# Zero-filling the unused rows of the layer-0 message log by DMA instead of masking them after the load, with the scheduling changes that go with it

A Trainium2 kernel in Tile, reviewed for correctness before it was run.

## The reference

~~~python
import numpy as np
import jax
import jax.numpy as jnp
def _softmax(x, axis=-1):
    return jax.nn.softmax(x, axis=axis)
def _gelu(x):
    return jax.nn.gelu(x, approximate=True)
def _silu(x):
    return jax.nn.silu(x)
def _sigmoid(x):
    return jax.nn.sigmoid(x)
def _layernorm(x, axis=-1, eps=1e-05):
    m = jnp.mean(x, axis=axis, keepdims=True)
    v = jnp.var(x, axis=axis, keepdims=True)
    return (x - m) / jnp.sqrt(v + eps)
def _scatter_add(tgt, idx, src, axis=0):
    return tgt.at[idx].add(src)
def _segment_sum(src, seg, n):
    return jax.ops.segment_sum(src, seg, n)
kernel_name = 'mk_gnn_resnorm_d2_gnn_r8_fe4812'
def setup_inputs(seed: int=0):
    np.random.seed(seed)
    _w = jnp.asarray
    def _rec_inputs():
        import jax
        import jax.numpy as jnp
        _gk = jax.random.key(seed)
        x = -0.0002117 + 1 * jax.random.normal(jax.random.fold_in(_gk, 1), (12500, 256), jnp.float32)
        src = jax.random.randint(jax.random.fold_in(_gk, 2), (200000,), 0, 12500, jnp.int32)
        dst = jax.random.randint(jax.random.fold_in(_gk, 3), (200000,), 0, 12500, jnp.int32)
        _o = jnp.argsort(dst, stable=True)
        src = src[_o]
        dst = dst[_o]
        edge_weight = jax.random.uniform(jax.random.fold_in(_gk, 13), (200000,), jnp.float32, 0.0, 1)
        return (x, src, dst, edge_weight)
    x, src, dst, edge_weight = _rec_inputs()
    def _L0_gnn_setup():
        import jax, jax.numpy as jnp
        import numpy as np
        N = 12500
        E = 200000
        DIN = 256
        DOUT = 128
        H = 4
        DH = DOUT // H
        ORDER = 1
        EPS = 1e-09
        NEG_SLOPE = 0.2
        def _leaky(x):
            return jnp.where(x >= 0, x, NEG_SLOPE * x)
        key = jax.random.key(seed)
        ks = jax.random.split(key, 8)
        feat_in = jax.random.normal(ks[0], (N, DIN), jnp.float32)
        row = jax.random.randint(ks[1], (E,), 0, N)
        col = jax.random.randint(ks[2], (E,), 0, N)
        adj_vals = jax.random.uniform(ks[3], (E,), jnp.float32)
        W = jax.random.normal(ks[4], (ORDER + 1, H, DIN, DH), jnp.float32) * 0.05
        b = jnp.zeros((ORDER + 1, H, DH), jnp.float32)
        att = jax.random.normal(ks[5], (ORDER, H, 2 * DH), jnp.float32) * 0.05
        scale = jnp.ones((ORDER + 1, H, DH), jnp.float32)
        offset = jnp.zeros((ORDER + 1, H, DH), jnp.float32)
        return {'feat_in': feat_in, 'row': row, 'col': col, 'adj_vals': adj_vals, 'W': W, 'b': b, 'att': att, 'scale': scale, 'offset': offset}
    _L0_gnn_all = _L0_gnn_setup()
    _L0_gnn_in = {k: v for k, v in _L0_gnn_all.items() if k in ('W', 'b', 'att', 'scale', 'offset')}
    del _L0_gnn_all
    def _L1_gnn_setup():
        import jax, jax.numpy as jnp
        import numpy as np
        N_NODES = 1250
        N_EDGES = 40000
        IN_DIM = 256
        OUT_DIM = 256
        LN_EPS = 1e-05
        key = jax.random.key(seed)
        ks = jax.random.split(key, 4)
        x = jax.random.normal(ks[0], (N_NODES, IN_DIM), dtype=jnp.float32)
        edge_index = jax.random.randint(ks[1], (2, N_EDGES), 0, N_NODES, dtype=jnp.int64)
        W_msg = jax.random.normal(ks[2], (2 * IN_DIM, OUT_DIM), dtype=jnp.float32) / np.sqrt(2 * IN_DIM)
        b_msg = jnp.zeros((OUT_DIM,), dtype=jnp.float32)
        W_upd = jax.random.normal(ks[3], (IN_DIM + OUT_DIM, OUT_DIM), dtype=jnp.float32) / np.sqrt(IN_DIM + OUT_DIM)
        b_upd = jnp.zeros((OUT_DIM,), dtype=jnp.float32)
        gamma = jnp.ones((OUT_DIM,), dtype=jnp.float32)
        beta = jnp.zeros((OUT_DIM,), dtype=jnp.float32)
        return {'x': x, 'edge_index': edge_index, 'W_msg': W_msg, 'b_msg': b_msg, 'W_upd': W_upd, 'b_upd': b_upd, 'gamma': gamma, 'beta': beta}
    _L1_gnn_all = _L1_gnn_setup()
    _L1_gnn_in = {k: v for k, v in _L1_gnn_all.items() if k in ('W_msg', 'b_msg', 'W_upd', 'b_upd', 'gamma', 'beta')}
    del _L1_gnn_all
    return {'x': x, 'src': src, 'dst': dst, 'edge_weight': edge_weight, 'L0_gnn_W': _L0_gnn_in['W'], 'L0_gnn_b': _L0_gnn_in['b'], 'L0_gnn_att': _L0_gnn_in['att'], 'L0_gnn_scale': _L0_gnn_in['scale'], 'L0_gnn_offset': _L0_gnn_in['offset'], 'L1_gnn_W_msg': _L1_gnn_in['W_msg'], 'L1_gnn_b_msg': _L1_gnn_in['b_msg'], 'L1_gnn_W_upd': _L1_gnn_in['W_upd'], 'L1_gnn_b_upd': _L1_gnn_in['b_upd'], 'L1_gnn_gamma': _L1_gnn_in['gamma'], 'L1_gnn_beta': _L1_gnn_in['beta']}
def reference(x, src, dst, edge_weight, L0_gnn_W, L0_gnn_b, L0_gnn_att, L0_gnn_scale, L0_gnn_offset, L1_gnn_W_msg, L1_gnn_b_msg, L1_gnn_W_upd, L1_gnn_b_upd, L1_gnn_gamma, L1_gnn_beta):
    import jax
    import jax.numpy as jnp
    def _L0_gnn_ref(feat_in, row, col, adj_vals, W, b, att, scale, offset):
        import jax, jax.numpy as jnp
        import numpy as np
        N = 12500
        E = 200000
        DIN = 256
        DOUT = 128
        H = 4
        DH = DOUT // H
        ORDER = 1
        EPS = 1e-09
        NEG_SLOPE = 0.2
        def _leaky(x):
            return jnp.where(x >= 0, x, NEG_SLOPE * x)
        feat = jax.nn.relu(jnp.einsum('nd,ohdk->ohnk', feat_in, W) + b[:, :, None, :])
        feat_self = feat[0]
        feat_nei = feat[1]
        a_self, a_neigh = (att[0, :, :DH], att[0, :, DH:])
        att_s = _leaky(jnp.einsum('hnk,hk->hn', feat_self, a_self))
        att_n = _leaky(jnp.einsum('hnk,hk->hn', feat_nei, a_neigh))
        edge_w = (att_s[:, row] + att_n[:, col]) * adj_vals
        msgs = edge_w[..., None] * feat_nei[:, col, :]
        agg = jax.vmap(lambda m: jax.ops.segment_sum(m, row, num_segments=N))(msgs)
        feat = jnp.stack([feat_self, agg], axis=0)
        mean = feat.mean(axis=-1, keepdims=True)
        var = feat.var(axis=-1, keepdims=True) + EPS
        feat = (feat - mean) * scale[:, :, None, :] * jax.lax.rsqrt(var) + offset[:, :, None, :]
        per_order = feat.transpose(0, 2, 1, 3).reshape(ORDER + 1, N, H * DH)
        feat_out = jnp.concatenate([per_order[o] for o in range(ORDER + 1)], axis=1)
        return feat_out
    def _L1_gnn_ref(x, edge_index, W_msg, b_msg, W_upd, b_upd, gamma, beta):
        import jax, jax.numpy as jnp
        import numpy as np
        N_NODES = 1250
        N_EDGES = 40000
        IN_DIM = 256
        OUT_DIM = 256
        LN_EPS = 1e-05
        row, col = (edge_index[0], edge_index[1])
        msg_in = jnp.concatenate([x[row], x[col]], axis=-1)
        messages = jax.nn.relu(msg_in @ W_msg + b_msg)
        aggregated = jax.ops.segment_sum(messages, col, num_segments=x.shape[0])
        h = jax.nn.relu(jnp.concatenate([x, aggregated], axis=-1) @ W_upd + b_upd)
        mu = jnp.mean(h, axis=-1, keepdims=True)
        var = jnp.mean(jnp.square(h - mu), axis=-1, keepdims=True)
        return (h - mu) * jax.lax.rsqrt(var + LN_EPS) * gamma + beta
    edge_index = jnp.stack([src, dst])
    x = _layernorm(x + _L0_gnn_ref(x, src, dst, edge_weight, L0_gnn_W, L0_gnn_b, L0_gnn_att, L0_gnn_scale, L0_gnn_offset), axis=-1)
    x = _layernorm(x + _L1_gnn_ref(x, edge_index, L1_gnn_W_msg, L1_gnn_b_msg, L1_gnn_W_upd, L1_gnn_b_upd, L1_gnn_gamma, L1_gnn_beta), axis=-1)
    return x
_drawn_inputs = setup_inputs
def setup_inputs(seed=0):
    import zlib
    import numpy as np
    out = dict(_drawn_inputs(seed))
    spreads = {'L0_gnn_b': (0.0, 0.1),
     'L0_gnn_scale': (1.0, 0.2),
     'L0_gnn_offset': (0.0, 0.1),
     'L1_gnn_b_msg': (0.0, 0.1),
     'L1_gnn_b_upd': (0.0, 0.511),
     'L1_gnn_gamma': (1.0, 0.2),
     'L1_gnn_beta': (0.0, 0.1)}
    factors = {}
    for name, (base, spread) in spreads.items():
        noise = np.random.default_rng([zlib.crc32(name.encode()), seed]).standard_normal(out[name].shape)
        drawn = base * np.exp(spread * noise) if base else spread * noise
        out[name] = jnp.asarray(drawn.astype(out[name].dtype))
    for name, factor in factors.items():
        out[name] = (out[name] * factor).astype(out[name].dtype)
    return out
~~~

## The kernel before

This version produced NaN or inf:

~~~text
NonfiniteError: log_62 has 30552 nan elements, 44.53125%
~~~

Parts that the change does not touch are left out, as marked.

~~~python
from collections import defaultdict, deque
from contextlib import ExitStack
import concourse.bass as bass
import concourse.tile as tile
from concourse import mybir
from concourse._compat import with_exitstack
import concourse._compat as _compat
def _warn_once_fixed(msg, *args, **kwargs):
    kwargs.pop("level", None)
_compat.warn_once_per_call_stack = _warn_once_fixed
_compat.log.warn_once_per_call_stack = _warn_once_fixed
FT = mybir.dt.float32
FR = mybir.dt.float32r
BF = mybir.dt.bfloat16
I32 = mybir.dt.int32
AF = mybir.ActivationFunctionType
OP = mybir.AluOpType
AX = mybir.AxisListType
P = 128
D = 256
HD = 128
H = 4
GT = 14
NR = 16
RW = 4
MW = HD + H + 2
CAPR = 608
CROWS = (120, 120, 120, 120, 128)
TG = 8
BIG = 4096.0
MAGIC = 1.5 * 2.0 ** 23
GC = 9
BB = 4
EPS_H = 1e-9
EPS_N = 1e-5
# ... lines 36 to 80 left out
):
    nc = tc.nc
    N = x.shape[0]
    E = src.shape[0]
    NB = -(-N // P)
    NT = -(-E // P)
    GE = GT * P
    NG = -(-E // GE)
    ROWS = NB * P
    ntile = [min(GT, NT - g * GT) for g in range(NG)]
    def nrows(t):
        return min(P, E - t * P)
    eng = mybir.EngineType
    fast = ctx.enter_context(ExitStack())
    fast.enter_context(tc.manual_schedule(engines={eng.PE, eng.Activation, eng.DVE, eng.SP, eng.Pool}))
    sync_dep = mybir.DependencyInfo(mybir.DependencyClass.Sync, mybir.DependencyReason.DATA)
    consts = ctx.enter_context(tc.tile_pool(name="consts", bufs=1))
    dram = ctx.enter_context(tc.tile_pool(name="dram", bufs=1, space=bass.MemoryType.DRAM))
    NBX = NB + 1
    GR = P * NR // RW
    log = dram.tile([NB * CAPR + (NG + 1) * GR, RW * MW], FT, name="log")
    reld = dram.tile([NG, P * NR], BF, name="reld")
    x1d = dram.tile([ROWS, D], FT, name="x1d")
    pd = dram.tile([ROWS, D], FT, name="pd")
    def bcast_row(ap1d, n):
        return ap1d.rearrange("(o n) -> o n", o=1).to_broadcast([P, n])
    srcf = consts.tile([P, NT], FT, name="srcf")
    rel = consts.tile([P, NT], FT, name="rel")
    srci = srcf.bitcast(I32)
    basei = consts.tile([1, NG], I32, name="basei")
    baseB = consts.tile([P, NG], FT, name="baseB")
    baseP = consts.tile([P, NG], FT, name="baseP")
    dcol = consts.tile([P, NG], FT, name="dcol")
    yl = consts.tile([P, NB, P], FT, name="yl")
    yh = consts.tile([P, NB, HD], FT, name="yh")
    bst = consts.tile([P, NB, 2, 6], FT, name="bst")
    atts = consts.tile([P, NB, H], FT, name="atts")
    dpj = consts.tile([P, P], FT, name="dpj")
    ident = consts.tile([P, P], FT, name="ident")
    tri = consts.tile([P, P], FT, name="tri")
    iotac = consts.tile([P, P], FT, name="iotac")
    pcol = consts.tile([P, 1], FT, name="pcol")
    ones = consts.tile([P, P], FT, name="ones")
    epsh = consts.tile([P, 1], FT, name="epsh")
    epsn = consts.tile([P, 1], FT, name="epsn")
    pos = consts.tile([NBX, 1], FT, name="pos")
    mx = consts.tile([NBX, 1], FT, name="mx")
    mask = consts.tile([P, NB], I32, name="mask")
    maskl = consts.tile([P, len(CROWS) - 1], I32, name="maskl")
    posb = consts.tile([P, NB], FT, name="posb")
    over = consts.tile([NBX, 1], FT, name="over")
    nc.gpsimd.iota(dpj, pattern=[[-1, P]], base=0, channel_multiplier=1,
                   allow_small_or_imprecise_dtypes=True)
    nc.gpsimd.iota(iotac, pattern=[[1, P]], base=0, channel_multiplier=0,
                   allow_small_or_imprecise_dtypes=True)
    nc.gpsimd.iota(pcol, pattern=[[0, 1]], base=0, channel_multiplier=1,
                   allow_small_or_imprecise_dtypes=True)
    nc.vector.memset(ones, 1.0)
    nc.vector.memset(epsh, EPS_H)
    nc.vector.memset(epsn, EPS_N)
    nc.vector.memset(pos, 0.0)
    nc.vector.memset(mx, 0.0)
    nc.vector.tensor_single_scalar(ident, dpj, 0.0, op=OP.is_equal)
    nc.vector.tensor_single_scalar(tri, dpj, 0.0, op=OP.is_ge)
    w0s = consts.tile([P, 2, 8, 32], FT, name="w0s")
    b0b = consts.tile([P, D], FT, name="b0b")
    atb = consts.tile([P, 2, H, 32], FT, name="atb")
    scb = consts.tile([P, D], FT, name="scb")
    ofb = consts.tile([P, D], FT, name="ofb")
    mvs = consts.tile([P, NB, 2], FT, name="mvs")
    rsd = consts.tile([P, NB], FT, name="rsd")
    nmr = consts.tile([P, NB], FT, name="nmr")
# ... lines 153 to 164 left out
    with ExitStack() as l0:
        dcp = l0.enter_context(tc.tile_pool(name="dcp", bufs=1))
        meta = l0.enter_context(tc.tile_pool(name="meta", bufs=2))
        xin = l0.enter_context(tc.tile_pool(name="xin", bufs=3))
        feat = l0.enter_context(tc.tile_pool(name="feat", bufs=2))
        srt = l0.enter_context(tc.tile_pool(name="srt", bufs=2))
        msgp = l0.enter_context(tc.tile_pool(name="msgp", bufs=2))
        ps = l0.enter_context(tc.tile_pool(name="ps0", bufs=2, space=bass.MemoryType.PSUM))
        iotaw = dcp.tile([P, GR], FT, name="iotaw")
        iotab = dcp.tile([P, NBX, GT], BF, name="iotab")
        iotaq = dcp.tile([P, P, GT], BF, name="iotaq")
        iotar = dcp.tile([P, NR, GT], BF, name="iotar")
        nlater = dcp.tile([P, GT, GT], BF, name="nlater")
        identb = dcp.tile([P, P], BF, name="identb")
        identk = dcp.tile([P, P], BF, name="identk")
        lessb = dcp.tile([P, P], BF, name="lessb")
        onesb = dcp.tile([P, 1], BF, name="onesb")
        less = dcp.tile([P, P], FT, name="less")
        less4 = dcp.tile([P, P], FT, name="less4")
        step = dcp.tile([P, P], FT, name="step")
        pcol1 = dcp.tile([P, 1], FT, name="pcol1")
        roww = dcp.tile([P, RW], FT, name="roww")
        quart = dcp.tile([P, 1], FT, name="quart")
        capc = dcp.tile([P, 1], FT, name="capc")
        nc.gpsimd.iota(iotaw, pattern=[[1, GR]], base=0, channel_multiplier=0,
                       allow_small_or_imprecise_dtypes=True)
        nc.gpsimd.iota(roww, pattern=[[1, RW]], base=0, channel_multiplier=RW,
                       allow_small_or_imprecise_dtypes=True)
        nc.vector.tensor_single_scalar(lessb, dpj, 0.0, op=OP.is_lt)
        nc.vector.tensor_single_scalar(less, dpj, 0.0, op=OP.is_lt)
        nc.vector.tensor_single_scalar(less4, less, float(RW), op=OP.mult)
        nc.vector.tensor_copy(identb, ident)
        nc.vector.tensor_single_scalar(identk, ident, BIG, op=OP.mult)
        nc.vector.tensor_single_scalar(step, dpj, -1.0, op=OP.is_equal)
        nc.vector.tensor_tensor(step, ident, step, op=OP.subtract)
        nc.vector.memset(onesb, 1.0)
        nc.vector.tensor_single_scalar(pcol1, pcol, 1.0, op=OP.add)
        nc.vector.tensor_copy(iotab, iotac[:, 0:NBX, None].to_broadcast([P, NBX, GT]))
        nc.vector.tensor_copy(iotar, iotac[:, 0:NR, None].to_broadcast([P, NR, GT]))
        nc.vector.tensor_copy(iotaq, iotac[:, :, None].to_broadcast([P, P, GT]))
        nc.vector.tensor_tensor(nlater, iotac[:, 0:GT, None].to_broadcast([P, GT, GT]),
                                iotac[:, None, 0:GT].to_broadcast([P, GT, GT]), op=OP.is_le)
        nc.vector.tensor_single_scalar(nlater, nlater, 256.0, op=OP.mult)
        nc.vector.tensor_scalar(quart, pcol, NB - 0.5, float(GR), op0=OP.is_gt, op1=OP.mult)
        nc.vector.tensor_single_scalar(quart, quart, 0.5 - 0.5 / RW, op=OP.add)
        nc.vector.tensor_single_scalar(capc, pcol, float(CAPR), op=OP.mult)
        brow = dcp.tile([1, NG], I32, name="brow")
        bf = dcp.tile([1, NG], FT, name="bf")
        topc = dcp.tile([1, NG], FT, name="topc")
# ... lines 214 to 225 left out
        TC = GC * GT
# ... lines 227 to 231 left out
        def meta_load(c):
            t0, nt, full = meta_span(c)
            raw[c] = []
            for i, ap in enumerate((src, dst, ew)):
                r = meta.tile([P, P], ap.dtype, name=f"mr{i}", bufs=1)
# ... lines 237 to 244 left out
        def meta_tasks(c):
            t0, nt, full = meta_span(c)
            st = {}
            def pad():
                blk[c] = meta.tile([P, TC], BF, name="blk")
                em[c] = meta.tile([P, 5, TC], BF, name="em")
# ... lines 251 to 253 left out
            def column(i):
                def f():
                    v = r = raw[c][i]
                    if i < 2:
                        v = meta.tile([P, P], FT, name=f"mf{i}", bufs=1)
                        nc.vector.tensor_copy(v[:nt], r[:nt])
                    st["pt"] = ps.tile([P, 512], FT, name="tp")
                    nc.tensor.transpose(st["pt"][:, :nt], v[:nt], ident[:nt, :nt])
                    if i == 2:
                        st["adj"] = meta.tile([P, TC], FT, name="adj", bufs=1)
# ... lines 264 to 266 left out
            def block():
                s = meta.tile([P, TC], I32, name="mi", bufs=1)
# ... lines 269 to 279 left out
            def rest():
                nc.vector.tensor_tensor(st["adj"][:, :nt], st["adj"][:, :nt], em[c][:, 2, :nt], op=OP.subtract)
            def mid():
                nc.scalar.copy(em[c][:, 3, :nt], st["adj"][:, :nt])
            def low():
# ... lines 285 to 295 left out
        def load_group(g):
            if g < NG:
                b = base_reg(g) if g else 0
                xw[g] = xin.tile([P, D], FT, name="xw")
                nc.sync.dma_start(xw[g], x[bass.ds(b, P), :])
            if g < NB:
                xb[g] = xin.tile([P, D], FT, name="xb")
# ... lines 303 to 306 left out
        def feat_tasks(g):
# ... lines 308 to 315 left out
            def transposes():
                tp = ps.tile([P, 512], FT, name="tp")
# ... lines 318 to 324 left out
            def keep():
                xT = feat.tile([P, 4, P], FT, name="xT", bufs=1)
# ... lines 327 to 329 left out
            def offsets():
                st["y"] = feat.tile([P, HD], FT, name="y")
                nc.vector.tensor_tensor(st["y"], xb[g][:, 0:HD], ofb[:, 0:HD], op=OP.add)
                nc.vector.tensor_tensor(yh[:, g, :], xb[g][:, HD:D], ofb[:, HD:D], op=OP.add)
            def project():
                fp = bank[g][:, 0:D] if ww else ps.tile([P, 512], FT, name="fs")[:, 0:D]
# ... lines 336 to 342 left out
            def bias():
                st["R"] = feat.tile([P, D], FT, name="R")
# ... lines 345 to 347 left out
            def att_mult():
                st["tm"] = feat.tile([P, D], FT, name="tm", bufs=1)
                nc.vector.tensor_tensor(flat(st["tm"]), flat(st["R"]),
                                        atb.rearrange("p o h k -> p (o h k)")[:, lo:hi], op=OP.mult)
            def mean_sum():
                st["m"] = feat.tile([P, 2 * H], FT, name="m")
                nc.vector.tensor_reduce(st["m"][:, o0 * H:o1 * H], heads(st["R"]), AX.X, OP.add)
            def att_sum():
                st["a"] = feat.tile([P, 2 * H], FT, name="a")
                nc.vector.tensor_reduce(st["a"][:, o0 * H:o1 * H], heads(st["tm"]), AX.X, OP.add)
            def centre():
                st["F"] = feat.tile([P, D + H], FT, name="F")
# ... lines 360 to 369 left out
            def square():
                st["q"] = feat.tile([P, HD], FT, name="q", bufs=1)
                nc.scalar.activation(st["q"], st["F"][:, 0:HD], AF.Square)
            def high():
                F3[g] = feat.tile([P, 3, HD + H], BF, name="F3")
                nc.scalar.copy(F3[g][:, 0], st["F"][:, HD:])
            def rest():
                st["r"] = feat.tile([P, HD + H], FT, name="r", bufs=1)
                nc.vector.tensor_tensor(st["r"], st["F"][:, HD:], F3[g][:, 0], op=OP.subtract)
            def mid():
                nc.scalar.copy(F3[g][:, 1], st["r"])
            def low3():
                nc.vector.tensor_tensor(F3[g][:, 2], st["r"], F3[g][:, 1], op=OP.subtract)
            def var():
                st["v"] = feat.tile([P, H], FT, name="v")
# ... lines 385 to 389 left out
            def norm():
                c = st["F"][:, 0:HD].rearrange("p (h k) -> p h k", h=H)
                nc.vector.tensor_tensor(c, c, st["v"][:, :, None].to_broadcast([P, H, 32]), op=OP.mult)
            def scale():
                c = st["F"][:, 0:HD]
# ... lines 395 to 399 left out
            def low_t():
                st["yt"] = ps.tile([P, 512], FT, name="tp")
                nc.tensor.transpose(st["yt"][:, :P], st["y"], ident)
            def low():
                nc.scalar.copy(yl[:, g, :], st["yt"][:, :P])
            w = lambda f: f if ww else None
            k = lambda f: f if bb else None
            return ((2, transposes), (4, keep), (6, project), (7, bias), (7, k(offsets)), (8, relu),
                    (9, att_mult), (9, mean_sum), (10, att_sum), (10, centre), (11, w(leaky_n)), (11, k(leaky_s)),
                    (11, k(square)), (12, w(high)), (12, k(var)), (13, w(rest)), (13, k(root)), (14, w(mid)),
                    (14, k(rstd)), (14, k(norm)), (15, w(low3)), (15, k(scale)), (15, k(put)),
                    (16, k(low_stats)), (16, k(low_t)), (17, k(low)))
        scatters = []
        bank = {}
        def sort_tasks(g):
# ... lines 415 to 417 left out
            CH = [(0, 5), (5, 5), (10, 4)]
            def small(name, w=1, dt=FT, bufs=2, p=NBX):
                st[name] = srt.tile([p, w], dt, name=name, bufs=bufs)
                return st[name]
            def hot():
                st["A"] = srt.tile([P, NBX, GT], BF, name="A")
                nc.vector.tensor_tensor(st["A"], iotab, blk[c][:, None, tl].to_broadcast([P, NBX, GT]),
                                        op=OP.is_equal)
            def twins():
                e = srt.tile([P, GT, GT], BF, name="e", bufs=1)
                b = blk[c][:, tl]
                nc.gpsimd.tensor_tensor(e, b[:, :, None].to_broadcast([P, GT, GT]),
                                        b[:, None, :].to_broadcast([P, GT, GT]), op=OP.subtract)
                nc.gpsimd.tensor_tensor(e, e, nlater, op=OP.add)
                st["e"] = e
            def twin_sum():
                nc.vector.tensor_single_scalar(st["e"], st["e"], 0.0, op=OP.is_equal)
                nc.vector.tensor_reduce(small("d", GT, p=P), st["e"], AX.X, OP.add)
            def ranks():
                bank[g] = ps.tile([P, 512], FT, name="fs")
                st["sm"] = bank[g][:, D + P:]
                st["V"] = bank[g][:, D:D + NBX]
                for t in range(GT):
                    nc.tensor.matmul(st["sm"][:NBX, 0:1], st["A"][:, :, t], onesb,
                                     start=(t == 0), stop=(t == GT - 1))
            def rows():
                r = small("rows")
                nc.vector.tensor_scalar(r, st["sm"][:NBX, 0:1], 1.0 / RW, quart[:NBX], op0=OP.mult, op1=OP.add)
                nc.vector.tensor_scalar(r, r, MAGIC, -MAGIC, op0=OP.add, op1=OP.add)
            def begins():
                r = st["rows"]
                nc.tensor.matmul(st["sm"][:NBX, 1:2], less[:NBX, :NBX], r, start=True, stop=True)
                for t in range(GT):
                    nc.tensor.matmul(st["V"], lessb, st["A"][:, :, t], start=(t == 0), stop=False)
                nc.tensor.matmul(st["V"], r.to_broadcast([NBX, P]), less4[:NBX, :NBX],
                                 start=False, stop=True)
            def vhigh():
                nc.scalar.copy(small("vh", NBX, BF, p=P), st["V"])
# ... lines 456 to 458 left out
            def shift():
                dl = small("dl")
                nc.vector.tensor_tensor(dl, pos, st["b0"], op=OP.subtract)
                nc.vector.tensor_tensor(dl, dl, capc[:NBX], op=OP.add)
                nc.vector.tensor_tensor(pos, pos, st["rows"], op=OP.add)
                nc.vector.tensor_tensor(mx, mx, st["b0"], op=OP.max)
            def reach():
                nc.vector.tensor_scalar(small("Z", GR, bufs=1), iotaw[:NBX], st["b0"], None, op0=OP.is_ge)
            def place_mm(i):
                def f():
                    a, n = CH[i]
                    wp = st["w", i] = ps.tile([P, 512], FT, name="wp")
                    o = wp[:, :n * NBX]
                    for k, v in enumerate(("vh", "vl")):
                        nc.tensor.matmul(o, identb, st[v][:, None, :].to_broadcast([P, n, NBX]),
                                         start=(k == 0), stop=False)
                    nc.tensor.matmul(o, identk, st["A"][:, :, a:a + n].rearrange("p b t -> p t b"),
                                     start=False, stop=True)
                return f
            def steps():
                nc.tensor.matmul(st["sm"][:NBX, 2:3], step[:NBX, :NBX], st["dl"], start=True, stop=True)
            def steps_keep():
                nc.scalar.copy(small("ds"), st["sm"][:NBX, 2:3])
            def target():
                for k in range(RW):
                    nc.tensor.matmul(st["sm"][:, 4 + k:5 + k],
                                     st["Z"].rearrange("b (p k) -> b k p", k=RW)[:, k], st["ds"],
                                     start=True, stop=True)
            def index():
                nc.vector.tensor_tensor(small("ix", RW, I32, bufs=4, p=P), st["sm"][:, 4:4 + RW], roww, op=OP.add)
            def place_max(i):
                def f():
# ... lines 491 to 504 left out
            def hot_r():
                st["rh"] = srt.tile([P, NR, GT], BF, name="rh", bufs=1)
                nc.vector.tensor_tensor(st["rh"], iotar, st["r"][:, None, :].to_broadcast([P, NR, GT]),
                                        op=OP.is_equal)
            def goods():
                st["mv"] = srt.tile([P, NR, 5, GT], BF, name="mv", bufs=1)
                nc.gpsimd.tensor_tensor(st["mv"], st["rh"][:, :, None, :].to_broadcast([P, NR, 5, GT]),
                                        em[c][:, None, :, tl].to_broadcast([P, NR, 5, GT]), op=OP.mult)
            def hot_q():
                st["qh"] = srt.tile([P, P, GT], BF, name="qh", bufs=1)
# ... lines 515 to 524 left out
            def extras():
                m = st["m"] = msgp.tile([P, NR, MW], FT, name="m")
# ... lines 527 to 530 left out
            def rel_in():
                st["rr"] = srt.tile([P, P * NR], BF, name="rr")
                nc.sync.dma_start(st["rr"], bcast_row(reld[g], P * NR))
            def hot_n():
                nc.vector.tensor_scalar(st["rr"], st["rr"], pcol1, None, op0=OP.is_equal)
                st["oT"] = st["rr"].rearrange("p (q r) -> p q r", r=NR)
            def message(i):
                def f():
                    r0, n = 3 * i, min(3, NR - 3 * i)
                    mp = st["mp", i] = ps.tile([P, 512], FT, name="mp")
                    for r in range(n):
# ... lines 542 to 545 left out
            def evict(i):
                def f():
                    r0, n = 3 * i, min(3, NR - 3 * i)
                    nc.scalar.copy(st["m"][:, r0:r0 + n, 0:HD + H],
                                   st.pop(("mp", i))[:, :n * (HD + H)].rearrange("p (r w) -> p r w", r=n))
                return f
            def scatter(k):
                def f():
                    ins = nc.gpsimd.indirect_dma_start(
                        out=log[:, :], out_offset=bass.IndirectOffsetOnAxis(ap=st["ix"][:, k:k + 1], axis=0),
                        in_=st["m"][:, k * RW:(k + 1) * RW].rearrange("p r w -> p (r w)"), in_offset=None).ins
                    tc.declare_no_dep(ins, group="log", reason="no two rows are the same")
                    tc.add_to_no_dep_group("log", ins)
                    scatters.append(ins)
                return f
            tasks = [(0, lambda: rel_group(g)), (0, hot), (0, twins), (1, ranks), (2, rows), (2, twin_sum),
                     (3, begins), (4, vhigh), (5, vlow), (5, shift), (5, reach), (6, place_mm(0)), (6, place_mm(1)),
                     (6, steps), (7, place_max(0)), (7, steps_keep), (8, place_max(1)), (8, place_mm(2)),
# ... lines 564 to 574 left out
        for f in meta_tasks(0):
            f()
        bp = ps.tile([P, 512], FT, name="fs")
        nc.tensor.matmul(bp[:, :NG], ones[0:1, :], bf, start=True, stop=True)
        nc.vector.tensor_copy(baseB, bp[:, :NG])
        nc.vector.tensor_scalar(baseP, baseB, pcol, None, op0=OP.add)
        nc.vector.memset(dcol, 0.0)
        if NG > 1:
            nc.vector.tensor_tensor(dcol[:, 0:NG - 1], baseB[:, 1:NG], baseB[:, 0:NG - 1], op=OP.subtract)
        work = defaultdict(list)
        for g in range(max(NG, NB)):
            t0 = TG * g
            if g > 1:
                work[t0 - 10].append(lambda g=g: load_group(g))
            if g < NG:
                for t, f in sort_tasks(g):
                    work[t0 + t].append(f)
            for t, f in feat_tasks(g):
                if f is not None:
                    work[t0 + t].append(f)
        for c in range(1, -(-NG // GC)):
            t0 = TG * GC * c
            work[t0 - 34].append(lambda c=c: meta_load(c))
            for k, f in enumerate(meta_tasks(c)):
                work[t0 - 22 + 2 * k].append(f)
        for t in sorted(work):
            for f in work[t]:
                f()
        lim = dcp.tile([P, 1], FT, name="lim")
        bad2 = dcp.tile([P, 1], FT, name="bad2")
        nc.vector.tensor_scalar(lim[:NBX], pcol[:NBX], NB - 0.5, 1.0e9, op0=OP.is_gt, op1=OP.mult)
        nc.vector.tensor_single_scalar(lim[:NBX], lim[:NBX], float(CAPR), op=OP.add)
        nc.vector.tensor_tensor(over, pos, lim[:NBX], op=OP.is_gt)
        nc.vector.tensor_scalar(lim[:NBX], pcol[:NBX], NB - 1.5, float(CAPR - CROWS[-1]),
                                op0=OP.is_lt, op1=OP.mult)
        nc.vector.tensor_tensor(bad2[:NBX], pos, lim[:NBX], op=OP.is_lt)
        nc.vector.tensor_tensor(over, over, bad2[:NBX], op=OP.add)
        nc.vector.tensor_single_scalar(bad2[:NBX], mx, float(GR), op=OP.is_gt)
        nc.vector.tensor_tensor(over, over, bad2[:NBX], op=OP.add)
        pb = ps.tile([P, 512], FT, name="fs")
        nc.tensor.matmul(pb[:, :NBX], pos.to_broadcast([NBX, P]), ident[:NBX, :NBX], start=True, stop=True)
        nc.vector.tensor_copy(posb, pb[:, :NB])
        nc.vector.tensor_single_scalar(pcol1, pcol, float(CAPR - CROWS[-1]), op=OP.add)
        nc.vector.tensor_scalar(mask, posb, pcol1, -1.0, op0=OP.is_gt, op1=OP.mult)
        row = 0
        for k, n in enumerate(CROWS[:-1]):
            nc.vector.tensor_single_scalar(pcol1, pcol, float(row), op=OP.add)
            nc.vector.tensor_scalar(maskl[:, k:k + 1], posb[:, NB - 1:NB], pcol1, -1.0, op0=OP.is_gt, op1=OP.mult)
            row += n
    late = ctx.enter_context(tc.tile_pool(name="late", bufs=1))
    bmb = late.tile([P, D], FT, name="bmb")
    wms = late.tile([P, 4, D], FT, name="wms")
    wmc = late.tile([P, 2, D], FT, name="wmc")
    xin = ctx.enter_context(tc.tile_pool(name="xin1", bufs=8))
    wk = ctx.enter_context(tc.tile_pool(name="wk", bufs=2))
    nc.scalar.dma_start(wms, wm.rearrange("(c p) n -> p c n", p=P))
    nc.scalar.dma_start(bmb, bcast_row(bm, D))
    def store_x1(b, ps, b1, queue):
        st = {}
        def transpose():
            st["tp"] = ps.tile([P, D], FT, name="tp", bufs=b1)
            nc.tensor.transpose(st["tp"][:, :HD], yl[:, b, :], ident)
        def store():
            t = wk.tile([P, D], FT, name="x1b", bufs=3)
# ... lines 639 to 646 left out
    Q = {}
# ... lines 648 to 650 left out
    def load_group(g):
        breg[g] = base_reg(g)
        xw[g] = xin.tile([P, D], FT, name="xw")
        nc.sync.dma_start(xw[g], x1d[bass.ds(breg[g], P), :])
    def prep(g, ps, b1):
        st = {}
        c = [slice(0, P), slice(P, D)]
        def transposes():
            tp = ps.tile([P, D], FT, name="tp", bufs=b1)
# ... lines 660 to 662 left out
        def keep():
            xT = wk.tile([P, D], FT, name="xT", bufs=4)
            nc.scalar.copy(xT, st["tp"])
            Q[g] = {"xT": xT}
        def mm0():
            st["qp"] = ps.tile([P, D], FT, name="qm", bufs=b1)
# ... lines 669 to 671 left out
        def bias():
            st["qf"] = wk.tile([P, D], FT, name="qf", bufs=1)
            nc.vector.tensor_tensor(st["qf"], st["qp"], bmb, op=OP.add)
        def high():
            st["qh"] = wk.tile([P, D], FR, name="qh", bufs=3)
            nc.vector.tensor_copy(st["qh"], st["qf"])
        def low():
            ql = wk.tile([P, D], FR, name="ql", bufs=3)
# ... lines 680 to 689 left out
    with ExitStack() as bar:
        lgp = bar.enter_context(tc.tile_pool(name="lgp", bufs=7))
        bw = bar.enter_context(tc.tile_pool(name="bw", bufs=2))
        ps = bar.enter_context(tc.tile_pool(name="ps1", bufs=3, space=bass.MemoryType.PSUM))
        spans, b = [], 0
        while b < NB:
            left = NB - b
            n = min(BB, left, 2 * b + 1) if left > BB + 1 else max(1, (left + 1) // 2)
            spans.append((b, n))
            b += n
        nbat = len(spans)
        S = {}
        nc.vector.tensor_copy(srci, srcf)
        owner = {b + i: (q, i, n) for q, (b, n) in enumerate(spans) for i in range(n)}
        NK = len(CROWS)
        lg, oh2, sums = {}, {}, {}
        def log_load(b, k):
            r, n = b * CAPR + sum(CROWS[:k]), CROWS[k]
            lg[b, k] = lgp.tile([P, 2, RW, MW], FT, name="lg")
            ins = nc.sync.dma_start(lg[b, k][:n, 0].rearrange("p r w -> p (r w)"), log[r:r + n, :]).ins
            if b == 0:
                for p in scatters[-32:]:
                    tc.add_manual_dep(ins, p.name, sync_dep, reason="all rows are in the log")
        def log_hot(b, k):
            t, n = lg[b, k], CROWS[k]
            if k == NK - 1 or b == NB - 1:
                mk = mask[:n, b:b + 1] if k == NK - 1 else maskl[:n, k:k + 1]
                v = t[:n, 0].rearrange("p r w -> p (r w)").bitcast(I32)
                nc.vector.tensor_tensor(v, v, mk.to_broadcast([n, RW * MW]), op=OP.bitwise_and)
            e = nc.vector if k == NK - 1 or b == NB - 1 else nc.gpsimd
            e.tensor_tensor(t[:n, 1, :, 0:HD].rearrange("p r (h k) -> p r h k", h=H),
                            t[:n, 0, :, 0:HD].rearrange("p r (h k) -> p r h k", h=H),
                            t[:n, 0, :, HD:HD + H, None].to_broadcast([n, RW, H, 32]), op=OP.mult)
            o = oh2[b, k] = lgp.tile([P, RW, P], FT, name="o2", bufs=3)
            for r in range(RW):
                nc.vector.tensor_scalar(o[:n, r], iotac[:n], t[:n, 0, r, MW - 2:MW - 1], t[:n, 0, r, MW - 1:MW],
                                        op0=OP.is_equal, op1=OP.mult)
        def log_sum(b, k):
            t, o, n = lg.pop((b, k)), oh2.pop((b, k)), CROWS[k]
            if k == 0:
                sums[b] = ps.tile([P, D], FT, name="sum", bufs=2)
            for r in range(RW):
                nc.tensor.matmul(sums[b], o[:n, r], t[:n, :, r, 0:HD],
                                 start=(k == 0 and r == 0), stop=(k == NK - 1 and r == RW - 1))
        def log_keep(b):
            q, i, n = owner[b]
            if i == 0:
                S[q] = bw.tile([P, BB, D], FT, name="S", bufs=1)
            nc.scalar.copy(S[q][:, i], sums.pop(b))
        bs = {}
        def heads_a(q):
            b, n = spans[q]
            A = bw.tile([P, BB, HD], FT, name="A", bufs=1)
# ... lines 743 to 751 left out
        def heads_b(q):
            b, n = spans[q]
            v = bw.tile([P, BB * H], FT, name="v")
# ... lines 755 to 767 left out
        def heads_d(q):
            b, n = spans[q]
            A = bs[q]["A"]
# ... lines 771 to 790 left out
        def proj_t(b):
            pps[b] = ps.tile([P, D], FT, name="tp", bufs=3)
            nc.tensor.transpose(pps[b][:, :P], yh[:, b, :], ident)
        def proj_k(b):
            xTs[b] = bw.tile([P, P], FT, name="xT", bufs=3)
            nc.scalar.copy(xTs[b], pps.pop(b)[:, :P])
        def proj_m(b):
            pps[b] = ps.tile([P, D], FT, name="qm", bufs=3)
            nc.tensor.matmul(pps[b], yl[:, b, :], wmc[:, 0, :], start=True, stop=False)
            nc.tensor.matmul(pps[b], xTs.pop(b), wmc[:, 1, :], start=False, stop=True)
        def proj_s(b):
            t = bw.tile([P, D], FT, name="pt", bufs=6)
            nc.scalar.activation(t, pps.pop(b), AF.Copy, scale=rsd[:, b:b + 1])
            nc.scalar.dma_start(pd[b * P:(b + 1) * P, :], t)
        def centre_proj():
            cs = ps.tile([P, D], FT, name="tp", bufs=3)
# ... lines 807 to 812 left out
        LA = 4
        for b in range(NB):
            for k in range(NK):
                t = b * NK + k
                work[t - LA].append(lambda b=b, k=k: log_load(b, k))
                work[t].append(lambda b=b, k=k: log_hot(b, k))
                work[t + 2].append(lambda b=b, k=k: log_sum(b, k))
            work[b * NK + NK + 2].append(lambda b=b: log_keep(b))
        work[5].append(centre_proj)
        tend = 0
        for q, (b, n) in enumerate(spans):
            t0 = (b + n) * NK + 3
            for d, f in ((0, heads_a), (1, heads_s), (2, heads_b), (3, heads_r), (4, heads_c), (5, heads_d),
                         (8, stats), (9, root), (10, rstd), (10, offset)):
                work[t0 + d].append(lambda q=q, f=f: f(q))
            for i in range(n):
                for d, f in ((8, proj_t), (9, proj_k), (11, proj_m), (13, proj_s)):
                    work[t0 + d + (NK - 1) * i].append(lambda b=b, i=i, f=f: f(b + i))
            tend = t0 + 13 + (NK - 1) * (n - 1)
        early = Side()
        for b in range(min(4, NB)):
            store_x1(b, ps, 3, nc.scalar)(early, tend - 60 + 4 * b)
        for g in range(min(2, NG)):
            early.add(tend - 30 + g, lambda g=g: load_group(g))
            prep(g, ps, 3)(early, tend - 10 + 4 * g)
        if NG > 2:
            early.add(tend, lambda: load_group(2))
        for t in range(min(work), tend + 1):
            early.begin(t)
            for f in work[t]:
# ... lines 843 to 845 left out
    flag = consts.tile([1, 1], I32, name="flag")
    last1 = ctx.enter_context(tc.tile_pool(name="last1", bufs=1))
    wus = last1.tile([P, 4, D], FT, name="wus")
    bub = last1.tile([P, D], FT, name="bub")
    gab = last1.tile([P, D], FT, name="gab")
    beb = last1.tile([P, D], FT, name="beb")
# ... lines 852 to 854 left out
    with ExitStack() as l1:
        fin = l1.enter_context(tc.tile_pool(name="fin", bufs=2))
        gat = l1.enter_context(tc.tile_pool(name="gat", bufs=8))
        oh = l1.enter_context(tc.tile_pool(name="oh1", bufs=3))
        ps = l1.enter_context(tc.tile_pool(name="ps2", bufs=2, space=bass.MemoryType.PSUM))
        def finish(g):
            st = {}
            c = [slice(0, P), slice(P, D)]
            def total():
                aggs[g] = fin.tile([P, D], FT, name="ag")
                nc.scalar.copy(aggs[g], agg.pop(g))
            def shift():
                if g + 1 < NG:
                    se = fin.tile([P, P], FT, name="se")
                    nc.vector.tensor_scalar(se, dpj, dcol[:, g:g + 1], None, op0=OP.is_equal)
                    Q[g]["se"] = se
            def transposes():
                tp = ps.tile([P, D], FT, name="tp", bufs=1)
# ... lines 873 to 875 left out
            def keep():
                st["aT"] = fin.tile([P, D], FT, name="aT")
                nc.scalar.copy(st["aT"], st["tp"])
            def upd(i):
                def f():
                    if i == 0:
                        st["up"] = ps.tile([P, D], FT, name="up", bufs=1)
# ... lines 883 to 885 left out
            def bias():
                st["h"] = fin.tile([P, D], FT, name="h", bufs=3)
# ... lines 888 to 890 left out
            def stats():
                st["bst"] = fin.tile([P, 6], FT, name="bst", bufs=4)
                nc.vector.bn_stats(st["bst"], st["h"])
            def aggr():
                st["mv"] = fin.tile([P, 2], FT, name="mv", bufs=4)
                st["rs"] = fin.tile([P, 1], FT, name="rs", bufs=4)
# ... lines 897 to 899 left out
            def recip():
                nc.vector.reciprocal(st["rs"], st["rs"])
                st["nm"] = fin.tile([P, 1], FT, name="nm", bufs=4)
                nc.vector.scalar_tensor_tensor(st["nm"], st["mv"][:, 0:1], -1.0, st["rs"],
                                               op0=OP.mult, op1=OP.mult)
            def apply(name):
                def f():
                    nm = st["nm"]
                    y = st["h"] if name == "h" else fin.tile([P, D], FT, name=name)
# ... lines 909 to 928 left out
        def check(work, s):
            one = lambda n, w: wk.tile([P, w], FT, name=n, bufs=1)
# ... lines 931 to 947 left out
            def both(i):
                v, r, top = views[i]
                return lambda: nc.vector.scalar_tensor_tensor(
                    bad[:r, i:i + 1], ext[:r, 2 * i:2 * i + 1], top + 0.5, ext[:r, 2 * i + 1:2 * i + 2],
                    op0=OP.is_gt, op1=OP.add)
            def rows():
                nc.vector.tensor_copy(bad[:NBX, 3:4], over)
            def total():
                nc.vector.tensor_reduce(bad[:, 4:5], bad[:, 0:4], AX.X, OP.add)
            def gather_up():
                pf = ps.tile([P, D], FT, name="tp", bufs=1)
# ... lines 959 to 975 left out
        def gather(s):
            g, j, n, k = steps[s]
            gb[s] = gat.tile([P, 2, D], FT, name="gb")
# ... lines 979 to 989 left out
        def stage_row(s):
# ... lines 991 to 993 left out
            drow[s] = oh.tile([P, 2 * P], I32, name="dr", bufs=5)
            nc.sync.dma_start(drow[s][:, :w], bcast_row(dst[e0:e0 + w], w))
        oTs = {}
        def stage_t(s):
            g, j, n, k = steps[s]
            nr = sum(nrows(g * GT + j + i) for i in range(n))
            oTs[s] = oh.tile([P, 2 * P], FR, name="oT")
# ... lines 1001 to 1003 left out
        def stage_a(s):
            g, j, n, k = steps[s]
            t0 = g * GT + j
            o = oh.tile([P, 2, P], FT, name="o", bufs=4)
            oT = oTs.pop(s)
            qp = ps.tile([P, 2, D], FT, name="qp", bufs=3)
# ... lines 1010 to 1042 left out
        def stage_c(s):
# ... lines 1044 to 1046 left out
            if j == 0:
                agg[g] = ps.tile([P, D], FT, name="agg")
# ... lines 1049 to 1064 left out
        GA = 4
# ... lines 1066 to 1099 left out
def slow_path(tc, x, src, dst, ew, out, c):
    nc = tc.nc
    N, E = x.shape[0], src.shape[0]
    rn = max(r for r in range(1, P + 1) if N % r == 0)
    re = max(r for r in range(1, P + 1) if E % r == 0)
    with ExitStack() as ctx:
        dram = ctx.enter_context(tc.tile_pool(name="sdram", bufs=1, space=bass.MemoryType.DRAM))
        sb = ctx.enter_context(tc.tile_pool(name="ssb", bufs=1))
        ps = ctx.enter_context(tc.tile_pool(name="sps", bufs=1, space=bass.MemoryType.PSUM))
        table = lambda name, w, extra=0: dram.tile([N + extra, w], FT, name=name)
        gt, st, yt, at = table("s_g", D), table("s_sum", D, P), table("s_y", D), table("s_att", H)
        x1t, pt, qt, aggt = table("s_x1", D), table("s_p", D), table("s_q", D), table("s_agg", D, P)
        zero = sb.tile([P, D], FT, name="szero")
        dump = sb.tile([P, 1], FT, name="sdump")
# ... lines 1114 to 1117 left out
        def tile_(r, w, name, dt=FT):
            return sb.tile([r, w], dt, name=name)
# ... lines 1120 to 1123 left out
        def transposed(t, r, name):
            tT = sb.tile([P, 2, r], FT, name=name)
            for i in range(2):
                tp = ps.tile([P, r], FT, name="stp")
# ... lines 1128 to 1130 left out
        def product(parts, r, name):
            acc = ps.tile([r, D], FT, name="smm")
# ... lines 1133 to 1169 left out
        def add_rows(tab, ap, i, idx, vals, r):
            row = sb.tile([r, r], I32, name="srow")
# ... lines 1172 to 1177 left out
            acc = ps.tile([r, D], FT, name="sacc")
# ... lines 1179 to 1256 left out
_INS = ["x", "src", "dst", "edge_weight", "L0_gnn_W", "L0_gnn_b", "L0_gnn_att", "L0_gnn_scale",
        "L0_gnn_offset", "L1_gnn_W_msg", "L1_gnn_b_msg", "L1_gnn_W_upd", "L1_gnn_b_upd",
        "L1_gnn_gamma", "L1_gnn_beta"]
def kernel(**inputs):
# ... lines 1261 to 1267 left out
    for name in _INS:
        a = _np.ascontiguousarray(inputs[name])
        arrays[f"in_{name}_dram"] = a
        args.append(nc.dram_tensor(f"in_{name}_dram", a.shape, _mybir.dt.from_np(a.dtype), kind="ExternalInput").ap())
    shape = inputs["x"].shape
    args.append(nc.dram_tensor("out_0_dram", shape, _mybir.dt.float32, kind="ExternalOutput").ap())
# ... lines 1274 to 1278 left out
~~~

## The change

Rows of the DRAM log that no scatter reaches held unwritten memory, so the load into `lg` saw NaN before the mask could remove it. This version writes zeros to the whole last block before the first scatter, and to the last 128 rows of every other block during the first half of the groups. Scatters that may reach those rows wait for the zero DMAs, and a new check on `mid` sends unusual inputs to the slow path. The mask tiles go away, Pool returns to automatic scheduling, and `tend` becomes the maximum over the spans.

~~~diff
--- before.py
+++ after.py
@@ -91,9 +91,9 @@
     def nrows(t):
         return min(P, E - t * P)
     eng = mybir.EngineType
     fast = ctx.enter_context(ExitStack())
-    fast.enter_context(tc.manual_schedule(engines={eng.PE, eng.Activation, eng.DVE, eng.SP, eng.Pool}))
+    fast.enter_context(tc.manual_schedule(engines={eng.PE, eng.Activation, eng.DVE, eng.SP}))
     sync_dep = mybir.DependencyInfo(mybir.DependencyClass.Sync, mybir.DependencyReason.DATA)
     consts = ctx.enter_context(tc.tile_pool(name="consts", bufs=1))
     dram = ctx.enter_context(tc.tile_pool(name="dram", bufs=1, space=bass.MemoryType.DRAM))
     NBX = NB + 1
@@ -124,11 +124,8 @@
     epsh = consts.tile([P, 1], FT, name="epsh")
     epsn = consts.tile([P, 1], FT, name="epsn")
     pos = consts.tile([NBX, 1], FT, name="pos")
     mx = consts.tile([NBX, 1], FT, name="mx")
-    mask = consts.tile([P, NB], I32, name="mask")
-    maskl = consts.tile([P, len(CROWS) - 1], I32, name="maskl")
-    posb = consts.tile([P, NB], FT, name="posb")
     over = consts.tile([NBX, 1], FT, name="over")
     nc.gpsimd.iota(dpj, pattern=[[-1, P]], base=0, channel_multiplier=1,
                    allow_small_or_imprecise_dtypes=True)
     nc.gpsimd.iota(iotac, pattern=[[1, P]], base=0, channel_multiplier=0,
@@ -185,8 +182,10 @@
         pcol1 = dcp.tile([P, 1], FT, name="pcol1")
         roww = dcp.tile([P, RW], FT, name="roww")
         quart = dcp.tile([P, 1], FT, name="quart")
         capc = dcp.tile([P, 1], FT, name="capc")
+        mid = dcp.tile([NBX, 1], FT, name="mid")
+        GZ = NG // 2
         nc.gpsimd.iota(iotaw, pattern=[[1, GR]], base=0, channel_multiplier=0,
                        allow_small_or_imprecise_dtypes=True)
         nc.gpsimd.iota(roww, pattern=[[1, RW]], base=0, channel_multiplier=RW,
                        allow_small_or_imprecise_dtypes=True)
@@ -408,9 +407,16 @@
                     (9, att_mult), (9, mean_sum), (10, att_sum), (10, centre), (11, w(leaky_n)), (11, k(leaky_s)),
                     (11, k(square)), (12, w(high)), (12, k(var)), (13, w(rest)), (13, k(root)), (14, w(mid)),
                     (14, k(rstd)), (14, k(norm)), (15, w(low3)), (15, k(scale)), (15, k(put)),
                     (16, k(low_stats)), (16, k(low_t)), (17, k(low)))
-        scatters = []
+        scatters, zeros = [], []
+        zero = dcp.tile([P, RW * MW], FT, name="zero")
+        nc.vector.memset(zero, 0.0)
+        def zero_rows(r, n):
+            ins = nc.sync.dma_start(log[r:r + n, :], zero[:n]).ins
+            tc.declare_no_dep(ins, group="log", reason="other rows")
+            tc.add_to_no_dep_group("zero", ins)
+            zeros.append(ins)
         bank = {}
         def sort_tasks(g):
             c, j = divmod(g, GC)
             tl = slice(j * GT, (j + 1) * GT)
@@ -461,8 +467,10 @@
                 nc.vector.tensor_tensor(dl, pos, st["b0"], op=OP.subtract)
                 nc.vector.tensor_tensor(dl, dl, capc[:NBX], op=OP.add)
                 nc.vector.tensor_tensor(pos, pos, st["rows"], op=OP.add)
                 nc.vector.tensor_tensor(mx, mx, st["b0"], op=OP.max)
+                if g == GZ - 1:
+                    nc.vector.tensor_copy(mid, pos)
             def reach():
                 nc.vector.tensor_scalar(small("Z", GR, bufs=1), iotaw[:NBX], st["b0"], None, op0=OP.is_ge)
             def place_mm(i):
                 def f():
@@ -554,10 +562,13 @@
                     ins = nc.gpsimd.indirect_dma_start(
                         out=log[:, :], out_offset=bass.IndirectOffsetOnAxis(ap=st["ix"][:, k:k + 1], axis=0),
                         in_=st["m"][:, k * RW:(k + 1) * RW].rearrange("p r w -> p (r w)"), in_offset=None).ins
                     tc.declare_no_dep(ins, group="log", reason="no two rows are the same")
+                    tc.declare_no_dep(ins, group="zero", reason="other rows")
                     tc.add_to_no_dep_group("log", ins)
                     scatters.append(ins)
+                    for p in zeros[-16:] if g >= GZ else zeros[:nz0] if g < 2 else []:
+                        tc.add_manual_dep(ins, p.name, sync_dep, reason="the rows left over are zero")
                 return f
             tasks = [(0, lambda: rel_group(g)), (0, hot), (0, twins), (1, ranks), (2, rows), (2, twin_sum),
                      (3, begins), (4, vhigh), (5, vlow), (5, shift), (5, reach), (6, place_mm(0)), (6, place_mm(1)),
                      (6, steps), (7, place_max(0)), (7, steps_keep), (8, place_max(1)), (8, place_mm(2)),
@@ -571,8 +582,11 @@
         load_group(0)
         load_l0_consts()
         load_group(1)
         load_norm_consts()
+        for r in range((NB - 1) * CAPR, NB * CAPR, P):
+            zero_rows(r, min(P, NB * CAPR - r))
+        nz0 = len(zeros)
         for f in meta_tasks(0):
             f()
         bp = ps.tile([P, 512], FT, name="fs")
         nc.tensor.matmul(bp[:, :NG], ones[0:1, :], bf, start=True, stop=True)
@@ -596,8 +610,11 @@
             t0 = TG * GC * c
             work[t0 - 34].append(lambda c=c: meta_load(c))
             for k, f in enumerate(meta_tasks(c)):
                 work[t0 - 22 + 2 * k].append(f)
+        for b in range(NB - 1):
+            work[8 + b * (GZ - 4) * TG // NB].append(
+                lambda b=b: zero_rows((b + 1) * CAPR - CROWS[-1], CROWS[-1]))
         for t in sorted(work):
             for f in work[t]:
                 f()
         lim = dcp.tile([P, 1], FT, name="lim")
@@ -608,20 +625,14 @@
         nc.vector.tensor_scalar(lim[:NBX], pcol[:NBX], NB - 1.5, float(CAPR - CROWS[-1]),
                                 op0=OP.is_lt, op1=OP.mult)
         nc.vector.tensor_tensor(bad2[:NBX], pos, lim[:NBX], op=OP.is_lt)
         nc.vector.tensor_tensor(over, over, bad2[:NBX], op=OP.add)
+        nc.vector.tensor_scalar(lim[:NBX], pcol[:NBX], NB - 1.5, 1.0e9, op0=OP.is_gt, op1=OP.mult)
+        nc.vector.tensor_single_scalar(lim[:NBX], lim[:NBX], float(CAPR - CROWS[-1]), op=OP.add)
+        nc.vector.tensor_tensor(bad2[:NBX], mid, lim[:NBX], op=OP.is_gt)
+        nc.vector.tensor_tensor(over, over, bad2[:NBX], op=OP.add)
         nc.vector.tensor_single_scalar(bad2[:NBX], mx, float(GR), op=OP.is_gt)
         nc.vector.tensor_tensor(over, over, bad2[:NBX], op=OP.add)
-        pb = ps.tile([P, 512], FT, name="fs")
-        nc.tensor.matmul(pb[:, :NBX], pos.to_broadcast([NBX, P]), ident[:NBX, :NBX], start=True, stop=True)
-        nc.vector.tensor_copy(posb, pb[:, :NB])
-        nc.vector.tensor_single_scalar(pcol1, pcol, float(CAPR - CROWS[-1]), op=OP.add)
-        nc.vector.tensor_scalar(mask, posb, pcol1, -1.0, op0=OP.is_gt, op1=OP.mult)
-        row = 0
-        for k, n in enumerate(CROWS[:-1]):
-            nc.vector.tensor_single_scalar(pcol1, pcol, float(row), op=OP.add)
-            nc.vector.tensor_scalar(maskl[:, k:k + 1], posb[:, NB - 1:NB], pcol1, -1.0, op0=OP.is_gt, op1=OP.mult)
-            row += n
     late = ctx.enter_context(tc.tile_pool(name="late", bufs=1))
     bmb = late.tile([P, D], FT, name="bmb")
     wms = late.tile([P, 4, D], FT, name="wms")
     wmc = late.tile([P, 2, D], FT, name="wmc")
@@ -711,13 +722,9 @@
                 for p in scatters[-32:]:
                     tc.add_manual_dep(ins, p.name, sync_dep, reason="all rows are in the log")
         def log_hot(b, k):
             t, n = lg[b, k], CROWS[k]
-            if k == NK - 1 or b == NB - 1:
-                mk = mask[:n, b:b + 1] if k == NK - 1 else maskl[:n, k:k + 1]
-                v = t[:n, 0].rearrange("p r w -> p (r w)").bitcast(I32)
-                nc.vector.tensor_tensor(v, v, mk.to_broadcast([n, RW * MW]), op=OP.bitwise_and)
-            e = nc.vector if k == NK - 1 or b == NB - 1 else nc.gpsimd
+            e = nc.vector if k == NK - 1 else nc.gpsimd
             e.tensor_tensor(t[:n, 1, :, 0:HD].rearrange("p r (h k) -> p r h k", h=H),
                             t[:n, 0, :, 0:HD].rearrange("p r (h k) -> p r h k", h=H),
                             t[:n, 0, :, HD:HD + H, None].to_broadcast([n, RW, H, 32]), op=OP.mult)
             o = oh2[b, k] = lgp.tile([P, RW, P], FT, name="o2", bufs=3)
@@ -827,9 +834,9 @@
                 work[t0 + d].append(lambda q=q, f=f: f(q))
             for i in range(n):
                 for d, f in ((8, proj_t), (9, proj_k), (11, proj_m), (13, proj_s)):
                     work[t0 + d + (NK - 1) * i].append(lambda b=b, i=i, f=f: f(b + i))
-            tend = t0 + 13 + (NK - 1) * (n - 1)
+            tend = max(tend, t0 + 13 + (NK - 1) * (n - 1))
         early = Side()
         for b in range(min(4, NB)):
             store_x1(b, ps, 3, nc.scalar)(early, tend - 60 + 4 * b)
         for g in range(min(2, NG)):
~~~

## The check

The check is the build for the chip, then a run in the instruction-level simulator with its race detector on. The run must end, and the outputs must be finite and agree with the reference within bounds. The ways it can end:

A. it passes
B. a data race: two accesses to the same memory (SBUF, PSUM or DRAM) that nothing orders, a PSUM bank conflict among them
C. a semaphore race: a wait that different increments can meet, or an increment or clear that is not ordered with a wait and can change what the wait sees
D. deadlock or hang: instructions wait on each other for ever, whether the build finds the cycle, the simulator stops, or the run times out
E. NaN or inf turns up in an output or on the way
F. wrong values: finite, but they differ from the reference by more than the check allows
G. a read of memory that was never written or still holds another tile's data, or an access out of bounds
H. the build refuses the kernel: no space, an operand or instruction that the hardware rules do not allow, or a check of the builder such as low-precision accumulation
I. the chip stops the program with an error

## The review, before the run

Sizes: N=12500 and E=200000 give NB=98, NT=1563, NG=112, GZ=56, GR=512. A log row is 536 fp32. The old message fits this: 30552/536 is 57 unwritten rows out of 128, so that block held about 551 of its 608 rows. Whole rows were missing, so the rows that scatters do write are finite.

**Row coverage.** A block of 128 sources gets about 18.35 edges per group, or about 4.96 log rows. Over 112 groups that is about 554, with a deviation near 12.
- Both `pos > 608` and `pos < 480` lie more than four deviations away.
- Rows 0..479 of blocks 0..96 are therefore all scattered. Rows 480..607 are zeroed by `zero_rows((b + 1) * CAPR - CROWS[-1], CROWS[-1])`.
- Block 97 has 84 nodes and gets about 380 rows. All 608 of its rows are zeroed in five DMAs (128×4+96).
- A zero row has zero weight, so it adds nothing to the sums.

**Zero against scatter, block 97.** Groups 0 and 1 wait on `zeros[:nz0]`, which is all five DMAs. Groups 2..55 have no explicit edge. Their `m` tile has two buffers, so writing `m` of g waits for the scatters of g-2. That chain holds even though Pool may now be reordered.

**Zero against scatter, other blocks.** The last zero is traced at step 8+96·416//98 = 415. Group 56 starts at 448, so `zeros` is complete when `zeros[-16:]` is evaluated.
- Groups 0..55 reach about row 278, far below 480, and `mid > 480` flags any exception. `mid` is written at g=55, before its use.
- Only 16 of the 102 zeros are named in the wait. The Trainium skill, "DMA: Bandwidth & Descriptors", says that issue order on a hardware queue does not give completion order.
- Tile spreads these DMAs over eight hardware semaphores. Later zeros or later awaited loads (`xw`, `rr`) on each semaphore carry the earlier counts.
- Row 480 of a block is first reached near group 97, hundreds of steps after the last zero.

**Dependency removal.** Zeros declare no dependence on group "log", and scatters declare none on group "zero". The first `log_load` waits on `scatters[-32:]`, and those scatters already follow the zeros. Scatters of groups below 56 run unordered beside zeros. This is safe if the detector uses the real indices; the earlier version already ran unordered scatters over `log[:, :]`.

**SBUF space.** `zero` costs 2144 bytes per partition and `mid` 32. The removed masks give back about 864.
- Adding the visible tiles gives about 131.5 KB for consts, 15.3 for dcp, 6.7 for meta, 6.1 for xin, 11.1 for feat, 24.4 for srt and 17.2 for msgp. The sum is about 212.3 KB.
- The Trainium skill, "SBUF — State Buffer", leaves about 208 KiB. It fits with several hundred bytes to spare, but some `small(...)` tiles are not visible.
- The previous version's log phase sums to a similar figure and built.

**`tend`.** The spans end 4,1,1. Span (92,4) puts `proj_s(95)` at 483+13+12=508, while the last span ends at 506. The old value dropped the `pd` store of block 95; the maximum restores it. The `early` tasks move by two steps. The `tp` and `qm` tiles live at once appear to stay within three buffers.

**Deadlock.** For data, the zero DMAs wait only on the `zero` memset, and the five for block 97 are issued on SP before group 0. Pool's own first-written tiles (`e`, `mv`) keep their tag order. No cycle shows.

**Names and closures.** `mid` in `shift` resolves to the tile, because the functions called `mid` are local to `meta_tasks` and `feat_tasks`. `nz0` is bound before any task runs. No visible line still uses `mask`, `maskl` or `posb`.

**PSUM.** l0 still has four tags × two banks. Dropping `pb` only removes a use.

Least trusted: the SBUF total in l0, then the partial wait `zeros[-16:]`.

A 0.64, B 0.09, C 0.02, D 0.04, E 0.05, F 0.04, G 0.03, H 0.08, I 0.01

Forecast: A

## The result

The version passed the check. It also gave the right result on a Trainium2 chip.

## Why

**Where the NaN came from.** The earlier run reported 30552 nan elements, 44.53125%. A log row is 4·134 = 536 numbers, so that is 57 rows, and 57 of 128 is exactly 44.53125%. Only the last chunk of a block has 128 rows, so the read was one such chunk. Its block had about 551 of 608 rows written. The old mask sat in `log_hot`, after the load had already read those rows.

**Why the zeros cover every row that is read.** `zero_rows((b + 1) * CAPR - CROWS[-1], CROWS[-1])` fills rows 480 to 607 of blocks 0 to 96. The five early DMAs fill all 608 rows of block 97. Rows 0 to 479 of the other blocks rely on the scatters, and the older check sets `over` where `pos` is below 480. A fill shorter than the last chunk could have left NaN again (not run).

**Why a zero row adds nothing.** A zero in column `MW - 2` does equal `iotac` at column 0, so the compare yields 1. The factor from `MW - 1` is zero, so the one-hot row is zero, and the values it meets in the matmul are zero too.

**Scatter after zero, block 97.** Groups 0 and 1 wait on `zeros[:nz0]`. Group 2 has no such edge, but its `m` takes one of the two `msgp` slots, which must first be released by the scatters of group 0. The `g < 2` therefore matches `bufs=2`. With three slots, group 2 would have lacked that chain (not run).

**Scatter after zero, other blocks.** The last fill is emitted at step 8 + 96·416//98 = 415 and group 56 starts at 448. So `zeros[-16:]` sees the full list of 102. By estimate, groups 0 to 55 reach about row 278. The new test on `mid` raises `over` if any block but the last has passed row 480 by then. Had the fills ended after a scatter into the same rows, zeros would have erased messages (not run).

**`tend`.** The spans end (92,4), (96,1), (97,1). `proj_s(95)` falls at 483 + 13 + 12 = 508, while the last span gives 506. In the lines shown, the old value stopped the loop before that store to `pd`. The maximum includes it. The earlier run failed on NaN and does not show what the old value would have done.

**Space.** `zero` and `mid` add 2176 bytes per partition while the removed masks free about 864. The build accepted this, though the margin is not shown.

**What the evidence does not settle.**
- From group 56 on, the wait names 16 of the 102 zero DMAs, and groups 0 and 1 name the first five. What covers the other 81 is not shown.
- Scatters of groups 0 to 55 may run beside zero DMAs for blocks 0 to 96 with the dependence declared away. The pass shows that the detector did not object, not whether it used real rows or the declaration.
- Whether the move of Pool out of `manual_schedule` was needed is unknown, since no run isolates it.

## On a chip

The order of the zero DMAs, issued on SP, against the scatters, issued on Pool, rests on waits: the Trainium skill, "DMA: Bandwidth & Descriptors", says that sharing an engine or queue does not order two DMAs, and only the completion semaphore does. The run on the chip gave the right result, which shows that order came out well there but not that every pair is ordered.

## The review in hindsight

The forecast of A was right. The step that decided it was the row coverage: the review divided 30552 by 536, found 57 of 128 rows, and argued, with an estimate of the edge counts for the scattered rows, that the fills plus the scatters write every row of every block. The `tend` arithmetic (508 against 506) and the link between `g < 2` and the two `m` buffers were also worked out and hold.

One step was thinner than it reads: "Later zeros or later awaited loads (`xw`, `rr`) on each semaphore carry the earlier counts." Nothing shown says which semaphore each DMA gets. What the code and the review's estimate do give is the distance: the fills end at step 415, and an average block reaches row 480 near group 97. Distance alone does not order a fill and a scatter.

Least trust went to the SBUF total, which the build settled in its favour. The review's other argument, that the earlier version's log phase sums to a similar figure and built, pointed the same way; the net growth here is about 1.3 KB, which by itself does not show that it fits.

## What to carry to other kernels

When a buffer is filled by scatters to computed rows, mark every row that a later load reads and find its writer; a mask after the load comes too late for a simulator that fills unwritten memory with NaN. When zeros and scatters share a buffer and their dependence is declared away, find the manual edge or slot chain that orders each overlapping pair, and count at which step the list of waited DMAs is complete. When spans have unequal lengths, take the end of the schedule as the maximum over them, not the last one's value.
